# A change to a kernel

A Trainium2 kernel in raw Bass. Each change is traced through the code before it is run; then its result is given, and at the end why.

## The inputs

From the reference program:

~~~python
kernel_name = 'mk_audio_tower_d4_tok_aud1d512_r4_e3b573'
~~~

The reference program's inputs, by name, type and shape:

~~~text
x: float32 [64, 5000]
L0_tok_weight: float32 [16, 5000, 128]
L0_tok_bias: float32 [16, 128]
L0_tok_mask: float32 [5000, 128]
L0_attn_ln_gamma: float32 [128]
L0_attn_ln_beta: float32 [128]
L0_attn_W_in: float32 [256, 128]
L0_attn_conv_w: float32 [256, 1, 3]
L0_attn_A: float32 [256, 16]
L0_attn_D: float32 [256]
L0_attn_dt_W1: float32 [64, 256]
L0_attn_dt_b1: float32 [64]
L0_attn_dt_W2: float32 [256, 64]
L0_attn_dt_b2: float32 [256]
L0_attn_W_out: float32 [128, 256]
L0_ffn_switch_w: float32 [16, 128]
L0_ffn_switch_b: float32 [16]
L0_ffn_expert_w: float32 [16, 128, 128]
L0_ffn_expert_b: float32 [16, 128]
L1_attn_W_qkvb: float32 [1544, 128]
L1_attn_W_o: float32 [128, 512]
L1_attn_ln_g: float32 [128]
L1_attn_ln_b: float32 [128]
L1_ffn_router_w: float32 [128, 8]
L1_ffn_router_b: float32 [8]
L1_ffn_Wi: float32 [8, 128, 512]
L1_ffn_Wh: float32 [8, 128, 512]
L1_ffn_b: float32 [8, 512]
L1_ffn_Wo: float32 [8, 128, 128]
L1_ffn_bo: float32 [8, 128]
L2_attn_Wvqkn_w: float32 [392, 128]
L2_attn_Wvqkn_b: float32 [392]
L2_attn_out_w: float32 [128, 128]
L2_attn_out_b: float32 [128]
L2_ffn_W: float32 [8, 128, 128]
L3_attn_W_q: float32 [8, 128, 64]
L3_attn_W_k: float32 [8, 128, 64]
L3_attn_W_v: float32 [8, 128, 64]
L3_attn_W_o: float32 [8, 64, 128]
L3_ffn_gamma_norm: float32 [128]
L3_ffn_Wq_w: float32 [128, 16384]
L3_ffn_Wq_b: float32 [16384]
L3_ffn_Wkv_w: float32 [128, 2048]
L3_ffn_Wkv_b: float32 [2048]
L3_ffn_aw1_w: float32 [1024, 100]
L3_ffn_aw1_b: float32 [100]
L3_ffn_aw2_w: float32 [100, 100]
L3_ffn_aw2_b: float32 [100]
L3_ffn_wz_g1: float32 [16384]
L3_ffn_wz_w1: float32 [16384, 256]
L3_ffn_wz_b1: float32 [256]
L3_ffn_wz_g2: float32 [256]
L3_ffn_wz_w2: float32 [256, 128]
L3_ffn_wz_b2: float32 [128]
~~~

## The kernel

This version passes the check below. Parts that the changes do not touch are left out, as marked.

~~~python
from contextlib import ExitStack
import concourse.bass as bass
from concourse import mybir
F32 = mybir.dt.float32
ALU = mybir.AluOpType
ACT = mybir.ActivationFunctionType
AX = mybir.AxisListType.X
P = 128
ROWS, PLACES = 64, 16
TOKENS = ROWS * PLACES
TILES = TOKENS // P
HALF = 512
# ... lines 13 to 31 left out
    def sb(self, name, shape, stack=None, dt=F32):
        return (stack or self.stack).enter_context(self.nc.sbuf_tensor(name, shape, dt))
# ... lines 34 to 42 left out
def constants(c, pool, s_zero, s_ident):
    nc = c.nc
    nc.gpsimd.memset(c.ident[:, :], 0.0).then_inc(s_zero, 1)
    nc.gpsimd.memset(c.half_neg[:, :], -0.5).then_inc(s_zero, 1)
    pool.wait_ge(s_zero, 2)
    nc.gpsimd.affine_select(out=c.ident[:, :], in_=c.ident[:, :], compare_op=ALU.not_equal, fill=1.0,
                            base=0, pattern=[[-1, P]], channel_multiplier=1).then_inc(s_ident, 1)
# ... lines 50 to 94 left out
def token_embedding(c, A):
# ... lines 96 to 100 left out
    with ExitStack() as st:
# ... lines 102 to 114 left out
        def _(sp):
# ... lines 116 to 121 left out
            with sp.Fori(1, GENE_TILES // SLOTS) as it:
                for s in range(SLOTS):
                    sp.wait_ge(s_used, it * SLOTS + (s + 1 - SLOTS))
# ... lines 125 to 127 left out
        def _(dve):
            with dve.Fori(0, GENE_TILES // SLOTS) as it:
                for s in range(SLOTS):
                    dve.wait_ge(s_load[s], it * 16 + 16)
# ... lines 132 to 143 left out
        def _(pe):
# ... lines 145 to 155 left out
            with pe.Fori(1, GENE_TILES // SLOTS - 1) as it:
                for s in range(SLOTS):
                    pe.wait_ge(s_masked, it * SLOTS + (s + 1))
# ... lines 159 to 203 left out
def mamba(c, A):
    nc = c.nc
    at, n_cols = columns(MAMBA)
    with ExitStack() as st:
        W = c.sb("mamba_w", [P, n_cols], st)
        def w(name, rows=P):
            return W[0:rows, at[name][0]:at[name][1]]
# ... lines 211 to 243 left out
        def _(sp):
            sp.dma_start(W[:, :], A["mamba"]).then_inc(s["w"], 16)
# ... lines 246 to 258 left out
        def _(act):
# ... lines 260 to 289 left out
            nc.scalar.activation(outT[:, :], psO[:, :], ACT.Copy).then_inc(s["outT"], 1)
# ... lines 291 to 408 left out
def picked_experts(c, name, W_dram, cols, n_exp, routed):
# ... lines 410 to 412 left out
    with ExitStack() as st:
        W = c.sb(name + "_w", [P, n_cols], st)
        def w(part, rows=P):
            return W[0:rows, at[part][0]:at[part][1]]
        norm = Norm(c, name + "_n", st)
        X = c.sb(name + "_x", [P, TILES, P], st)
        XT = c.sb(name + "_xT", [P, TOKENS], st)
# ... lines 420 to 426 left out
        s = {k: c.sem(f"{name}_{k}") for k in ("w", "x", "xps", "xT", "out", "taken", "ord", "ones", "even", "odd",
                                               "folded")}
        if routed:
# ... lines 430 to 434 left out
            KT = c.sb(name + "_kT", [n_exp, TOKENS], st)
# ... lines 436 to 456 left out
        def _(sp):
            sp.dma_start(W[:, :], W_dram).then_inc(s["w"], 16)
# ... lines 459 to 469 left out
        def _(act):
            act.wait_ge(s["xps"], 1)
            nc.scalar.activation(XT[:, :], psT[:, :], ACT.Copy).then_inc(s["xT"], 1)
            if routed:
# ... lines 474 to 476 left out
                nc.scalar.activation(KT[:, :], psT[0:n_exp, :], ACT.Copy).then_inc(s["kT"], 1)
# ... lines 478 to 545 left out
        def _(pe):
# ... lines 547 to 555 left out
            transpose_tokens(c, psT, X).then_inc(s["xps"], 1)
            pe.wait_ge(s["w"], 16)
            pe.wait_ge(s["xT"], 1)
# ... lines 559 to 608 left out
def linear_attention(c, A):
    nc = c.nc
    at, n_cols = columns(LINEAR_COLS)
    with ExitStack() as st:
        W = c.sb("linear_w", [P, n_cols], st)
        def w(part):
            return W[:, at[part][0]:at[part][1]]
        norm = Norm(c, "linear_n", st)
        X = c.sb("linear_x", [P, TILES, P], st)
        XT = c.sb("linear_xT", [P, TOKENS], st)
# ... lines 619 to 631 left out
        def _(sp):
            sp.dma_start(W[:, :], A["linear"]).then_inc(s["w"], 16)
# ... lines 634 to 637 left out
        def _(act):
            act.wait_ge(s["xps"], 1)
            nc.scalar.activation(XT[:, :], psT[:, :], ACT.Copy).then_inc(s["xT"], 1)
# ... lines 641 to 680 left out
        def _(pe):
            mm = nc.tensor.matmul
            pe.wait_ge(s["x"], 1)
            transpose_tokens(c, psT, X).then_inc(s["xps"], 1)
            pe.wait_ge(s["w"], 16)
            pe.wait_ge(s["xT"], 1)
# ... lines 687 to 734 left out
def lay_causal(np, x, A):
    def heads(a):
        return np.transpose(a, (1, 0, 2)).reshape(P, CHEADS * CDIM)
# ... lines 738 to 741 left out
def causal_attention(c, A):
# ... lines 743 to 746 left out
    with ExitStack() as st:
        W = c.sb("causal_w", [P, n_cols], st)
        def w(part):
            return W[:, at[part][0]:at[part][1]]
        norm = Norm(c, "causal_n", st)
        X = c.sb("causal_x", [P, TILES, P], st)
        XT = c.sb("causal_xT", [P, TOKENS], st)
# ... lines 754 to 780 left out
        def _(sp):
            sp.dma_start(W[:, :], A["causal"]).then_inc(s["w"], 16)
# ... lines 783 to 791 left out
        def _(act):
            act.wait_ge(s["xps"], 1)
            nc.scalar.activation(XT[:, :], psT[:, :], ACT.Copy).then_inc(s["xT"], 1)
            for u in range(0, proj, 2):
                act.wait_ge(s["pps"], u + 1)
                nc.scalar.activation(projected(u), psS[:, u % 4, :], ACT.Copy).then_inc(s["pact"], 1)
# ... lines 798 to 848 left out
        def _(pe):
            mm = nc.tensor.matmul
            pe.wait_ge(s["x"], 1)
            transpose_tokens(c, psT, X).then_inc(s["xps"], 1)
            pe.wait_ge(s["w"], 16)
            pe.wait_ge(s["xT"], 1)
# ... lines 855 to 910 left out
TRACKS = MOE * PICKS
SPLIT = 3
GROUPS = 2
MEMBERS = MOE // GROUPS
# ... lines 915 to 919 left out
def lay_lstm(np, x, A):
# ... lines 921 to 926 left out
    col = np.arange(MEMBERS * PLACES)
# ... lines 928 to 939 left out
def lstm_experts(c, A):
    nc = c.nc
    at, n_cols = columns(LSTM_COLS)
    with ExitStack() as st:
        W = c.sb("lstm_w", [P, n_cols], st)
        def w(part, rows=P):
            return W[0:rows, at[part][0]:at[part][1]]
        def sb(name, shape, dt=F32):
            return c.sb("lstm_" + name, shape, st, dt)
        norm = Norm(c, "lstm_n", st)
        X, XT = sb("x", [P, TILES, P]), sb("xT", [P, TOKENS])
# ... lines 951 to 994 left out
        def _(sp):
            first = at["wi"][0]
            sp.dma_start(W[:, 0:first], A["lstm"][:, 0:first]).then_inc(s["w"], 16)
            sp.dma_start(W[:, first:], A["lstm"][:, first:]).then_inc(s["large"], 16)
# ... lines 999 to 1002 left out
        def _(pool):
            nc.gpsimd.memset(cell[:, :, :], 0.0).then_inc(s["zero"], 1)
            nc.gpsimd.memset(hT[:, :, :], 0.0).then_inc(s["zero"], 1)
            nc.gpsimd.tensor_copy(ident16[:, :], c.ident[0:TRACKS, 0:TRACKS]).then_inc(s["idb"], 1)
# ... lines 1007 to 1009 left out
            pool.wait_ge(s["xT"], 1)
# ... lines 1011 to 1033 left out
        def _(act):
            a = nc.scalar.activation
            act.wait_ge(s["xps"], 1)
            a(XT[:, :], psG[:, 0:2, :].rearrange("p a n -> p (a n)"), ACT.Copy).then_inc(s["xT"], 1)
            act.wait_ge(s["gap"], 1)
            a(ratio[:, 0, :], ratio[:, 1, :], ACT.Exp).then_inc(s["ratio"], 1)
            for r in range(TRACKS):
                act.wait_ge(s["bps"], 2 * r + 1)
                a(maskB[:, r, 0:HALF], psG[:, 2 * r % 4, :], ACT.Copy).then_inc(s["bact"], 1)
# ... lines 1043 to 1060 left out
        def _(dve):
# ... lines 1062 to 1105 left out
            dve.wait_ge(s["mps"], 1)
# ... lines 1107 to 1134 left out
        def _(pe):
            mm = nc.tensor.matmul
            tr = nc.tensor.transpose
# ... lines 1138 to 1140 left out
            ins.then_inc(s["xps"], 1)
            pe.wait_ge(s["w"], 16)
            pe.wait_ge(s["xT"], 1)
# ... lines 1144 to 1151 left out
            ins.then_inc(s["mps"], 1)
# ... lines 1153 to 1158 left out
            for i in range(TILES):
                for g in range(GROUPS):
                    first = (i * GROUPS + g) * TRACKS // GROUPS
# ... lines 1162 to 1179 left out
            def inputs(parity, g):
                bank = 2 * parity + g
# ... lines 1182 to 1194 left out
            def body(t, parity, first, last):
                for g in range(GROUPS):
                    pe.wait_ge(h_row[g], t + 1)
                    tr(psH[:, g, 0:P], hrow[:, g, :], c.ident[:, :]).then_inc(h_ps[g], 1)
# ... lines 1199 to 1231 left out
DHEADS, DDIM = 8, 64
ROLLS = 2
ZBUFS = 3
FEAT = 2 * DDIM
SEQ, BATCH = ROWS, PLACES
# ... lines 1237 to 1240 left out
CHAINS = 2
DMEMBERS = PAIRS // CHAINS
# ... lines 1243 to 1255 left out
def lay_delta(np, x, A):
# ... lines 1257 to 1267 left out
    A["delta"] = pack(np, DELTA_COLS, {
        "roll": rolled.reshape(-1, P).T, "sign": np.tile(sign, (P, 1)),
# ... lines 1270 to 1274 left out
def delta_attention(c, A):
    nc = c.nc
    at, n_cols = columns(DELTA_COLS)
    with ExitStack() as st:
        W = c.sb("delta_w", [P, n_cols], st)
        def w(part):
            return W[:, at[part][0]:at[part][1]]
        def sb(name, shape):
            return c.sb("delta_" + name, shape, st)
        n1, n2 = Norm(c, "delta_n1", st), Norm(c, "delta_n2", st)
        X = sb("x", [P, TILES, P])
        XT = sb("xT", [P, BATCH, SEQ])
# ... lines 1287 to 1302 left out
        psM = c.ps("delta_psM", [P, 2 * CHAINS, HALF], st)
# ... lines 1304 to 1315 left out
        def bank(h, k, chain):
# ... lines 1317 to 1351 left out
        def _(sp):
            first = at["roll"][0]
            sp.dma_start(W[:, 0:first], A["delta"][:, 0:first]).then_inc(s["w"], 16)
            sp.dma_start(W[:, first:], A["delta"][:, first:]).then_inc(s["roll"], 16)
        @block.gpsimd
        def _(pool):
# ... lines 1358 to 1368 left out
            def each(part, first=0):
                return w(part)[:, first:].unsqueeze(1).broadcast_to([P, PAIRS, SEQ - first])
# ... lines 1371 to 1384 left out
        def _(act):
            a = nc.scalar.activation
            act.wait_ge(s["xps"], 1)
            a(XT[:, :, :].rearrange("p b l -> p l b"),
              psGS[:, :, :].rearrange("p a k -> p (a k)").rearrange("p (l b) -> p l b", b=BATCH), ACT.Copy
              ).then_inc(s["xT"], 1)
# ... lines 1391 to 1402 left out
            for h in range(DHEADS):
                for k, (group, by) in enumerate(DSTEPS):
                    for chain in range(CHAINS):
                        if by == "scalar":
                            ready(act, h, k, chain)
                            a(mats[group][:, chain, :, :, :].rearrange("p n j t -> p (n j t)"),
                              bank(h, k, chain)[:, 0:len(group) * DMEMBERS * SEQ], ACT.Copy).then_inc(s["scalar"], 1)
                        fill(work, h, k * CHAINS + chain)
            for j in range(PAIRS):
                act.wait_ge(s["ops"], j + 1)
                a(OT[:, :, j * P:(j + 1) * P], psM[:, j % 2, :].rearrange("p (k t) -> p k t", t=P), ACT.Copy
                  ).then_inc(s["oT"], 1)
            act.wait_ge(s["aps"], 1)
            a(AT[:, :].rearrange("p (l b) -> p b l", b=BATCH),
              psGS[:, :, :].rearrange("p a k -> p (a k)").rearrange("p (b l) -> p b l", l=SEQ), ACT.Copy
              ).then_inc(s["aT"], 1)
        @block.vector
        def _(dve):
# ... lines 1421 to 1461 left out
            for h in range(DHEADS):
                for k, (group, by) in enumerate(DSTEPS):
                    for chain in range(CHAINS):
                        if by == "vector":
                            ready(dve, h, k, chain)
                            name, js = group[0], members(chain)
                            src = bank(h, k, chain)[:, 0:DMEMBERS * SEQ].rearrange("p (j t) -> p j t", t=SEQ)
# ... lines 1469 to 1471 left out
                            elif name == "O":
                                src = bank(h, k, chain)[:, 0:DMEMBERS * (DDIM + 1)].rearrange(
# ... lines 1474 to 1480 left out
                            else:
# ... lines 1482 to 1489 left out
                                v.tensor_copy(sumq[:, chain, jj:jj + 1],
                                              bank(h, k, chain)[:, DMEMBERS * SEQ:DMEMBERS * SEQ + 1])
# ... lines 1492 to 1507 left out
        def _(pe):
            mm = nc.tensor.matmul
            tr = nc.tensor.transpose
            xt = XT[:, :, :].rearrange("p b l -> p (b l)")
            gs = psGS[:, :, :].rearrange("p a k -> p (a k)")
            pe.wait_ge(s["x"], 1)
            for i in range(TILES):
                ins = tr(gs[:, i * P:(i + 1) * P], X[:, i, :], c.ident[:, :])
            ins.then_inc(s["xps"], 1)
            pe.wait_ge(s["w"], 16)
            pe.wait_ge(s["xT"], 1)
# ... lines 1519 to 1536 left out
            def project(h, u):
# ... lines 1538 to 1541 left out
                col = at["roll"][0] + ((kq * DHEADS + h) * (ROLLS + 1) + roll) * FEAT
                mm(psY[:, n % 2, :], W[:, col:col + FEAT], xt[:, half * HALF:(half + 1) * HALF],
# ... lines 1544 to 1560 left out
            for h in range(DHEADS):
                pe.wait_ge(s["lists"], 4 * h + 4)
                for k, (group, by) in enumerate(DSTEPS):
                    for chain in range(CHAINS):
# ... lines 1565 to 1573 left out
                        for i, name in enumerate(group):
                            left, right = OPERANDS[name]
                            for jj in range(DMEMBERS):
                                col = (i * DMEMBERS + jj) * width
                                for rows in lo_hi:
                                    j = chain * DMEMBERS + jj
                                    lhs, rhs = matrix(left, h, j, rows), matrix(right, h, j, rows)
                                    dst = bank(h, k, chain)[rows, col:col + width]
# ... lines 1582 to 1584 left out
                        if group[0] in QSUMS:
                            j = chain * DMEMBERS + QSUMS.index(group[0])
                            col = DMEMBERS * SEQ
                            for r in range(ROLLS):
                                for b, rows in enumerate(lo_hi):
                                    ins = mm(bank(h, k, chain)[rows, col:col + 1],
# ... lines 1591 to 1596 left out
            for j in range(PAIRS):
                if j >= 2:
                    pe.wait_ge(s["oT"], j - 1)
                flat = psM[:, j % 2, :]
                for k in range(4):
                    ins = tr(flat[:, k * P:(k + 1) * P],
                             O[:, j, 2 * k:2 * k + 2, :].rearrange("p h d -> p (h d)"), c.ident[:, :])
# ... lines 1604 to 1609 left out
                             OT[:, k, q * HALF:(q + 1) * HALF], start=k == 0, stop=k == 3)
            ins.then_inc(s["aps"], 1)
            pe.wait_ge(s["aT"], 1)
            for i in range(TILES):
                ins = tr(psY[:, i // 4, i % 4 * P:(i % 4 + 1) * P], AT[:, i * P:(i + 1) * P], c.ident[:, :])
            ins.then_inc(s["back"], 1)
GROUPS8, GHEADS, GDIM, LATENT = 8, 16, 128, 100
ZDIM = GROUPS8 * GHEADS * GDIM
FF2 = 2 * P
SPANS = P // 32
# ... lines 1620 to 1630 stand in the diff
    wk, wv = g["Wkv_w"][:, :GROUPS8 * GDIM], g["Wkv_w"][:, GROUPS8 * GDIM:]
    bk, bv = g["Wkv_b"][:GROUPS8 * GDIM].reshape(GROUPS8, GDIM), g["Wkv_b"][GROUPS8 * GDIM:].reshape(GROUPS8, GDIM)
    t = np.arange(P)
    row = t // PLACES
# ... lines 1635 to 1641 stand in the diff
        "parity_scaled": (row[:, None] % 2 == np.arange(2)).astype(np.float32) * np.float32(GDIM ** -0.5),
        "parity": (row[:, None] % 2 == np.arange(2)).astype(np.float32),
        "row": (row[:, None] == np.arange(2 * SPANS)).astype(np.float32),
        "same_row": (row[:, None] == row[None, :]).astype(np.float32),
        "one": np.ones((P, 1), np.float32),
        "w1_b": tiled(g["wz_b1"]), "g2": tiled(g["wz_g2"]),
        "w2": np.transpose(g["wz_w2"].reshape(2, P, P), (1, 0, 2)).reshape(P, 2 * P), "w2_b": tiled(g["wz_b2"])})
    per = []
    for i in range(GROUPS8):
# ... lines 1651 to 1657 stand in the diff
        GROUPS8, P, GHEADS * FF2)
def grouped_attention(c, A):
    nc = c.nc
    at, n_pre = columns(PRE_COLS)
    gat, n_group = columns(GROUP_COLS)
    outer = ExitStack()
    with outer:
        W = c.sb("g_pre", [P, n_pre], outer)
        def w(part, rows=P):
            return W[0:rows, at[part][0]:at[part][1]]
        XT = c.sb("g_xT", [P, TOKENS], outer)
        wS = c.sb("g_wS", [P, TILES, 2, LATENT], outer)
# ... lines 1670 to 1683 stand in the diff
            return c.sb("gc_" + name, shape, st)
        norm = Norm(c, "gc_n", st)
# ... lines 1686 to 1691 stand in the diff
        top, tot = sb("top", [P, TILES]), sb("tot", [P, TILES])
        topf, totf = sb("topf", [LATENT, ROWS]), sb("totf", [LATENT, ROWS])
        psT = c.ps("gc_psT", [P, TOKENS], st)
# ... lines 1695 to 1701 stand in the diff
        block = st.enter_context(nc.Block())
        @block.sync
        def _(sp):
            sp.dma_start(W[:, :], A["g_pre"]).then_inc(s["w"], 16)
            for gg in range(2):
                sp.dma_start(G[:, gg, :], A["g_qkv"][gg, :, :]).then_inc(s_g[gg], 16)
                sp.dma_start(W1[:, gg, :, :].rearrange("p h f -> p (h f)"), A["g_w1"][gg, :, :]).then_inc(s_w[gg], 16)
        @block.gpsimd
        def _(pool):
            nc.gpsimd.memset(wT[:, :, :, :], 0.0).then_inc(s["zero"], 1)
            norm.power(pool)
            pool.wait_ge(s["ss"], 1)
            nc.gpsimd.tensor_tensor(rn[:, :], ss[:, :], c.half_neg[:, 0:TILES], ALU.pow).then_inc(s["rn"], 1)
        @block.scalar
        def _(act):
            a = nc.scalar.activation
            act.wait_ge(s["xps"], 1)
            a(XT[:, :], psT[:, :], ACT.Copy).then_inc(s["xT"], 1)
            act.wait_ge(s["m_bias"], 1)
            act.wait_ge(s["a1ps"], 1)
            a(A1[:, :], psW[0:LATENT, :], ACT.Silu, bias=m[:, :]).then_inc(s["a1"], 1)
            act.wait_ge(s["wps"], 1)
            a(wl[:, :, :].rearrange("p b t -> p (b t)"), psT[0:LATENT, :], ACT.Identity, bias=w("aw2_b", LATENT)
              ).then_inc(s["lat"], 1)
            act.wait_ge(s["sub"], 1)
            a(tk[:, :, :], tk[:, :, :], ACT.Exp).then_inc(s["exp"], 1)
            act.wait_ge(s["sublat"], 1)
            a(wl[:, :, :], wl[:, :, :], ACT.Exp).then_inc(s["explat"], 1)
            act.wait_ge(s["copied"], 1)
            a(wS[:, :, 1, :], wcopy[:, :, :], ACT.Identity, scale=w("parity_scaled")[:, 1:2])
        @block.vector
        def _(dve):
# ... lines 1734 to 1737 left out
            o.after(v.tensor_tensor(sq[:, :, :], X[:, :, :], X[:, :, :], ALU.mult))
            o.after(v.tensor_reduce(ss[:, :], sq[:, :, :], AX, ALU.add))
            v.tensor_scalar_max(ss[:, :], ss[:, :], NORM_FLOOR ** 2).then_inc(s["ss"], 1)
            dve.wait_ge(s["w"], 16)
            dve.wait_ge(s["rn"], 1)
            for i in range(TILES):
                ins = v.tensor_scalar(X[:, i, :], X[:, i, :], rn[:, i:i + 1], float(P) ** 0.5, ALU.mult, ALU.mult)
            o.after(ins)
            v.tensor_tensor(X[:, :, :], X[:, :, :], w("gamma").unsqueeze(1).broadcast_to([P, TILES, P]), ALU.mult
                            ).then_inc(s["x"], 1)
# ... lines 1748 to 1753 stand in the diff
            o.after(v.tensor_reduce(top[:, :], tk[:, :, :], AX, ALU.max))
            v.tensor_tensor(tk[:, :, :], tk[:, :, :], top[:, :].unsqueeze(2).broadcast_to([P, TILES, LATENT]),
                            ALU.subtract).then_inc(s["sub"], 1)
            dve.wait_ge(s["lat"], 1)
# ... lines 1758 to 1763 stand in the diff
            o.after(v.tensor_scalar_mul(tot[:, :], tot[:, :], 0.5 / PLACES))
            v.tensor_tensor(tk[:, :, :], tk[:, :, :], tot[:, :].unsqueeze(2).broadcast_to([P, TILES, LATENT]),
                            ALU.mult).then_inc(s["p1"], 1)
            dve.wait_ge(s["explat"], 1)
            o.after(v.tensor_reduce(totf[:, :], wl[:, :, :], AX, ALU.add))
            o.after(v.reciprocal(totf[:, :], totf[:, :]))
            o.after(v.tensor_scalar_mul(totf[:, :], totf[:, :], 0.5 / LATENT))
            o.after(v.tensor_tensor(wl[:, :, :], wl[:, :, :],
                                    totf[:, :].unsqueeze(2).broadcast_to([LATENT, ROWS, PLACES]), ALU.mult))
            dve.wait_ge(s["p1ps"], 1)
            v.tensor_tensor(wl[:, :, :].rearrange("p b t -> p (b t)"), wl[:, :, :].rearrange("p b t -> p (b t)"),
                            psW[0:LATENT, :], ALU.add).then_inc(s["wl"], 1)
            dve.wait_ge(s["wl"], 1)
            dve.wait_ge(s["zero"], 1)
            for par in range(2):
                rows = wl[:, :, :].rearrange("p (n r) t -> p n r t", r=2)[:, :, par, :]
                v.tensor_copy(wT[:, par, :, :].rearrange("p (n r) t -> p n r t", r=2)[:, :, par, :], rows)
            dve.wait_ge(s["wlps"], 1)
            v.tensor_copy(wcopy[:, :, :], psX[:, :, :, 0:LATENT].rearrange("p a i l -> p (a i) l")
                          ).then_inc(s["copied"], 1)
            dve.wait_ge(s["copied"], 1)
            v.tensor_scalar_mul(wS[:, :, 0, :], wcopy[:, :, :], w("parity_scaled")[:, 0:1])
        @block.tensor
        def _(pe):
            mm, tr = nc.tensor.matmul, nc.tensor.transpose
            pe.wait_ge(s["w"], 16)
            for g in range(GROUPS8):
# ... lines 1791 to 1796 stand in the diff
            pe.wait_ge(s["m"], 1)
            pe.wait_ge(s["xT"], 1)
            for q in range(2):
# ... lines 1800 to 1805 stand in the diff
                   start=True, stop=True)
            for i in range(TILES):
                ins = mm(psX[:, i // 4, i % 4, 0:LATENT], A1[:, i * P:(i + 1) * P], w("aw2", LATENT),
                         start=True, stop=True)
            ins.then_inc(s["wps"], 1)
            pe.wait_ge(s["p1"], 1)
            for i in range(TILES):
                ins = tr(psW[0:LATENT, i * P:(i + 1) * P], tk[:, i, :], c.ident[:, :])
            ins.then_inc(s["p1ps"], 1)
            pe.wait_ge(s["wl"], 1)
            flat = wl[:, :, :].rearrange("p b t -> p (b t)")
# ... lines 1817 to 1834 stand in the diff
        top, tot = sb("top", [P, SPANS, 4]), sb("tot", [P, 2, SPANS, 4])
        PT = sb("pT", [LATENT, SPANS, 2, ROWCOLS])
        BT = sb("bT", [P, ROWCOLS])
        DD = sb("dd", [P, ROWCOLS])
        dred = sb("dred", [P, PLACES])
        zT = sb("zT", [P, GHEADS, 8, PLACES])
        psS = c.ps("gh_psS", [P, 4, HALF], st)
        psA = c.ps("gh_psA", [P, ROWCOLS], st)
        psR = c.ps("gh_psR", [P, 2, HALF], st)
        psH = c.ps("gh_psH", [P, HALF], st)
        names = ("kzero", "gzero", "round", "read", "aps", "aT", "sps", "max", "sub", "exp", "total", "inv", "norm", "vvps",
# ... lines 1846 to 1848 left out
        class Slot:
            def __init__(self, it, col):
                self.it, self.col = it, col
                known = isinstance(it, int)
                v = it * TURN + col if known else None
                self.opens = not known or v < UNITS
                self.mids = not known or 1 <= v <= UNITS
                self.closes = not known or 2 <= v
                self.later = not known or v >= 3
                self.preps = self.col % TILES == TILES - 1 and (not known or v < UNITS - 1)
                self.first = known and v == 0
# ... lines 1860 to 1866 stand in the diff
                return self.it * TURN + (self.col + k)
            def rounds(self, k):
                return self.it * (8 * TURN + 2 * PREP) + (self.base + k)
            def loads(self, k):
                n = self.col // TILES + k
                return n % 2, self.it * 16 + (n // 2 + 1) * 16
        def slots(eng, body):
            for col in range(2):
                body(Slot(0, col))
            with eng.Fori(0, UNITS // TURN - 1) as it:
                for col in range(2, TURN + 2):
                    body(Slot(it, col))
            for col in range(2, TURN + 2):
                body(Slot(UNITS // TURN - 1, col))
        def g(gg, part):
            return G[:, gg, gat[part][0]:gat[part][1]]
        @block.sync
        def _(sp):
            with sp.Fori(1, GROUPS8 // 2) as it:
                for gg in range(2):
                    sp.wait_ge(s["aps"], it * TURN + (gg * TILES + TILES - TURN))
                    sp.wait_ge(s["w1s"], it * 2 * W1_PARTS + (gg + 1 - 2) * W1_PARTS)
                    sp.dma_start(G[:, gg, :], A["g_qkv"][bass.ds(it * 2 + gg, 1), :, :].rearrange("a p n -> (a p) n")
                                 ).then_inc(s_g[gg], 16)
                    sp.wait_ge(s["hps"], it * TURN + (gg * TILES + TILES - TURN))
                    sp.dma_start(W1[:, gg, :, :].rearrange("p h f -> p (h f)"),
                                 A["g_w1"][bass.ds(it * 2 + gg, 1), :, :].rearrange("a p n -> (a p) n")
                                 ).then_inc(s_w[gg], 16)
        @block.gpsimd
        def _(pool):
            def scale_w1(gg, part):
                hh = slice(part * GHEADS // W1_PARTS, (part + 1) * GHEADS // W1_PARTS)
                nc.gpsimd.tensor_tensor(W1[:, gg, hh, :], W1[:, gg, hh, :],
                                        g(gg, "g1")[:, hh].unsqueeze(2).broadcast_to([P, GHEADS // W1_PARTS, FF2]),
                                        ALU.mult).then_inc(s["w1s"], 1)
            nc.gpsimd.memset(KT[:, :, :, :, :], 0.0).then_inc(s["kzero"], 1)
            nc.gpsimd.memset(hacc[:, :, :], 0.0).then_inc(s["gzero"], 1)
            nc.gpsimd.memset(dacc[:, :, :], 0.0).then_inc(s["gzero"], 1)
            def body(t):
                if t.first:
                    pool.wait_ge(s_g[0], 16)
                    pool.wait_ge(s_w[0], 16)
                    for part in range(W1_PARTS):
                        scale_w1(0, part)
                if t.opens:
                    pool.wait_ge(s["inv"], t.units(1))
                    b = t.col % 2
                    nc.gpsimd.tensor_tensor(PR[:, b, :, :, :], PR[:, b, :, :, :],
                                            tot[:, b, :, :].unsqueeze(3).broadcast_to([P, SPANS, 4, LATENT]),
                                            ALU.mult).then_inc(s["norm"], 1)
                part = t.tile - 3
                if 0 <= part < W1_PARTS and (not isinstance(t.it, int) or t.it * TURN + t.col < UNITS - TILES):
                    gg, loads = t.loads(1)
                    pool.wait_ge(s_g[gg], loads)
                    pool.wait_ge(s_w[gg], loads)
                    scale_w1(gg, part)
            slots(pool, body)
        @block.scalar
        def _(act):
            a = nc.scalar.activation
            def rounds(t, k, n, put):
                for r in range(n):
                    act.wait_ge(s["round"], t.rounds(k + r + 1))
                    put(r, psR[:, r % 2, :]).then_inc(s["read"], 1)
            def prep(t, k, gg):
                def put(r, bank):
                    q = r % 2
                    half = slice(q * HALF, (q + 1) * HALF)
                    if r < 2:
                        pairs = slice(q * ROWS // 4, (q + 1) * ROWS // 4)
                        rows = bank.rearrange("p (n r t) -> p n r t", r=2, t=PLACES)
                        for par in range(2):
                            ins = a(KT[:, par, pairs, par, :], rows[:, :, par, :], ACT.Identity, bias=g(gg, "bk"))
                        return ins
# ... lines 1941 to 1949 stand in the diff
                    return ins
                rounds(t, k, PREP, put)
            def body(t):
                if t.first:
                    act.wait_ge(s["kzero"], 1)
                    prep(t, -PREP, 0)
                k = 0
                if t.opens:
                    rounds(t, 0, ROUNDS, lambda r, bank: a(
                        QT[:, 4 * r:4 * r + 4, :].rearrange("p h t -> p (h t)"), bank, ACT.Copy))
                    k += ROUNDS
                if t.preps:
                    prep(t, k, 1 - t.group)
                    k += PREP
                if t.mids:
                    rounds(t, k, SPANS, lambda r, bank: a(
                        PT[:, r, :, :].rearrange("p a b -> p (a b)"), bank[0:LATENT, :], ACT.Copy))
                    act.wait_ge(s["bps"], t.units(0))
                    a(BT[:, :], psA[:, :], ACT.Copy).then_inc(s["bT"], 1)
                if t.opens:
                    act.wait_ge(s["sub"], t.units(1))
                    b = t.col % 2
                    a(PR[:, b, :, :, :], PR[:, b, :, :, :], ACT.Exp).then_inc(s["exp"], 1)
                if t.mids:
                    act.wait_ge(s["zps"], t.units(0))
                    for q in (0, 1):
                        ins = a(zT[:, :, 2 * q:2 * q + 2, :].rearrange("p h r t -> p r h t"),
                                psS[:, q, :].rearrange("p (r h t) -> p r h t", r=2, h=GHEADS), ACT.Copy)
                    ins.then_inc(s["zact"], 1)
            slots(act, body)
        @block.vector
        def _(dve):
            v = nc.vector
            def body(t):
                b = t.col % 2
                if t.opens:
# ... lines 1986 to 1992 stand in the diff
                    v.tensor_reduce(top[:, :, :], sc, AX, ALU.max).then_inc(s["max"], 1)
                if t.mids:
                    dve.wait_ge(s["vvps"], t.units(0))
                    v.tensor_tensor(VV[:, :], psA[:, 0:P], w("same_row"), ALU.mult).then_inc(s["vv"], 1)
                if t.opens:
                    dve.wait_ge(s["max"], t.units(1))
                    v.tensor_tensor(PR[:, b, :, :, :], sc,
                                    top[:, :, :].unsqueeze(3).broadcast_to([P, SPANS, 4, LATENT]), ALU.subtract
                                    ).then_inc(s["sub"], 1)
# ... lines 2002 to 2005 left out
                if t.closes:
                    dve.wait_ge(s["hps"], t.units(-1))
                    v.tensor_tensor(hacc[:, t.out_tile, :], hacc[:, t.out_tile, :], psH[:, 0:FF2], ALU.add
                                    ).then_inc(s["h"], 1)
                if t.mids:
                    dve.wait_ge(s["zps"], t.units(0))
                    for q in (2, 3):
                        ins = v.tensor_copy(zT[:, :, 2 * q:2 * q + 2, :].rearrange("p h r t -> p r h t"),
                                            psS[:, q, :].rearrange("p (r h t) -> p r h t", r=2, h=GHEADS))
# ... lines 2015 to 2021 left out
                    v.tensor_tensor(dacc[:, t.mid_tile, :], dacc[:, t.mid_tile, :], dred[:, :], ALU.add)
# ... lines 2023 to 2025 left out
        def _(pe):
            mm, tr = nc.tensor.matmul, nc.tensor.transpose
            keys = KT[:, :, :, :, :].rearrange("p a n r t -> p a (n r t)")
            def round_(t, k, r, put, first=False):
                if not (first and r < 2):
                    pe.wait_ge(s["read"], t.rounds(k + r - 1))
                put(r, psR[:, r % 2, :]).then_inc(s["round"], 1)
            def prep(t, k, gg, loads):
                pe.wait_ge(s_g[gg], loads)
                def put(r, bank):
                    q = r % 2
# ... lines 2037 to 2054 stand in the diff
            def body(t):
                pieces = [3, 3, 2, 3, 2, 3]
                done = [0]
                def out_heads():
                    if not t.closes:
                        return
                    if done[0] == 0:
                        pe.wait_ge(s["zact"], t.units(-1))
                        pe.wait_ge(s["zdve"], t.units(-1))
                        if t.later:
                            pe.wait_ge(s["h"], t.units(-2))
                        if t.out_tile == 0:
                            n = (t.col - 2) // TILES + 1
                            pe.wait_ge(s["w1s"], t.it * 2 * W1_PARTS + n * W1_PARTS)
                    for h in range(done[0], done[0] + pieces[0]):
                        ins = mm(psH[:, 0:FF2], zT[:, h, :, :].rearrange("p r t -> p (r t)"),
                                 W1[:, t.out_group, h, :], start=h == 0, stop=h == GHEADS - 1)
# ... lines 2072 to 2074 left out
                if t.first:
                    prep(t, -PREP, 0, 16)
                k = 0
                if t.opens:
                    if t.tile == 0:
                        gg, loads = t.loads(0)
                        pe.wait_ge(s_g[gg], loads)
                    def queries(r, bank):
                        for h in range(4):
                            lo = gat["q"][0] + (4 * r + h) * GDIM
                            ins = mm(bank[:, h * P:(h + 1) * P], G[:, t.group, lo:lo + GDIM],
                                     XT[:, t.tile * P:(t.tile + 1) * P], start=True, stop=True)
# ... lines 2087 to 2091 left out
                if t.opens:
                    pe.wait_ge(s["read"], t.rounds(ROUNDS))
                    if t.closes:
                        pe.wait_ge(s["cread"], t.units(-1))
                    for par in range(2):
                        for q in range(SPANS):
                            lo, row = t.tile * P + q * 32, 2 * q + par
                            ins = mm(psA[q * 32:(q + 1) * 32, :],
                                     keys[:, par, lo:lo + 32],
                                     QT[:, :, row * PLACES:(row + 1) * PLACES], start=par == 0, stop=par == 1)
                    ins.then_inc(s["aps"], 1)
                out_heads()
                if t.opens:
                    pe.wait_ge(s["aT"], t.units(1))
                    for hh in range(HALVES8):
                        for q in range(SPANS):
                            span = slice(q * 32, (q + 1) * 32)
                            ins = mm(psS[:, q, hh * 2 * LATENT:(hh + 1) * 2 * LATENT], AT[span, hh * P:(hh + 1) * P],
                                     wS[span, t.tile, :, :].rearrange("p r l -> p (r l)"), start=True, stop=True)
                    ins.then_inc(s["sps"], 1)
                if t.preps:
                    gg, loads = t.loads(1)
                    prep(t, k, gg, loads)
                    k += PREP
                if t.mids:
                    if t.closes:
                        pe.wait_ge(s["cread"], t.units(-1))
                    mm(psA[:, 0:P], VT[:, t.mid_group, t.mid_tile * P:(t.mid_tile + 1) * P],
                       VT[:, t.mid_group, t.mid_tile * P:(t.mid_tile + 1) * P], start=True, stop=True
                       ).then_inc(s["vvps"], 1)
                    pe.wait_ge(s["norm"], t.units(0))
                    def turned(q, bank):
                        for j in range(4):
                            par, hh = j // 2, j % 2
                            ins = tr(bank[0:LATENT, j * P:(j + 1) * P], PR[:, (t.col - 1) % 2, q, 2 * hh + par, :],
                                     c.ident[:, :])
# ... lines 2128 to 2136 left out
                if t.mids:
                    pe.wait_ge(s["read"], t.rounds(k + SPANS))
                    pe.wait_ge(s["vv"], t.units(0))
                    cols = wT[:, :, :, :].rearrange("p r b t -> p r (b t)")
                    for par in range(2):
                        for q in range(SPANS):
                            lo = t.mid_tile * P + q * 32
                            ins = mm(psA[q * 32:(q + 1) * 32, :], cols[:, par, lo:lo + 32], PT[:, q, par, :],
                                     start=par == 0, stop=par == 1)
                    ins.then_inc(s["bps"], 1)
                out_heads()
                if t.mids:
                    pe.wait_ge(s["bT"], t.units(0))
                    if t.opens:
                        pe.wait_ge(s["sub"], t.units(1))
                    for par in range(2):
                        for q in range(SPANS):
                            span = slice(q * 32, (q + 1) * 32)
                            ins = mm(psS[:, q, par * ROWCOLS:(par + 1) * ROWCOLS],
                                     V[span, t.mid_group, t.mid_tile, par, :], BT[span, :], start=True, stop=True)
# ... lines 2157 to 2159 left out
def project_out(c, w, hacc, dacc):
    nc = c.nc
    with ExitStack() as st:
        def sb(name, shape):
            return c.sb("go_" + name, shape, st)
        E = sb("e", [P, TILES, 2 * SPANS, PLACES])
        n2, rz, ss, rh = (sb(n, [P, TILES]) for n in ("n2", "rz", "ss", "rh"))
# ... lines 2167 to 2172 left out
        names = ("e", "n2ps", "n2", "rz", "pre", "h1", "ss", "rh", "h1n", "tps", "hT", "ops", "sum", "silu", "ord")
# ... lines 2174 to 2176 left out
        def _(pool):
            pool.wait_ge(s["n2"], 1)
            nc.gpsimd.tensor_tensor(rz[:, :], n2[:, :], c.half_neg[:, 0:TILES], ALU.pow).then_inc(s["rz"], 1)
            pool.wait_ge(s["ss"], 1)
            nc.gpsimd.tensor_tensor(rh[:, :], ss[:, :], c.half_neg[:, 0:TILES], ALU.pow).then_inc(s["rh"], 1)
        @block.scalar
        def _(act):
            a = nc.scalar.activation
            act.wait_ge(s["pre"], 1)
            a(h1[:, :, :], hacc[:, :, :], ACT.Silu).then_inc(s["h1"], 1)
            act.wait_ge(s["tps"], 1)
            a(hT[:, :, :], psT[:, :, :], ACT.Copy).then_inc(s["hT"], 1)
# ... lines 2189 to 2191 left out
        def _(dve):
            v = nc.vector
            o = Order(dve, s["ord"])
            for i in range(TILES):
                ins = v.tensor_tensor(E[:, i, :, :], dacc[:, i, :].unsqueeze(1).broadcast_to([P, 2 * SPANS, PLACES]),
# ... lines 2197 to 2201 left out
            for i in range(TILES):
                ins = v.tensor_scalar(hacc[:, i, :], hacc[:, i, :], rz[:, i:i + 1], float(ZDIM) ** 0.5,
                                      ALU.mult, ALU.mult)
            o.after(ins)
            v.tensor_tensor(hacc[:, :, :], hacc[:, :, :], w("w1_b").unsqueeze(1).broadcast_to([P, TILES, FF2]),
# ... lines 2207 to 2209 left out
            o.after(v.tensor_reduce(ss[:, :], sq[:, :, :], AX, ALU.add))
            v.tensor_scalar_max(ss[:, :], ss[:, :], NORM_FLOOR ** 2).then_inc(s["ss"], 1)
# ... lines 2212 to 2224 left out
        def _(pe):
            mm, tr = nc.tensor.matmul, nc.tensor.transpose
# ... lines 2227 to 2232 left out
            for k in range(2):
                for i in range(TILES):
                    ins = tr(psT[:, k, i * P:(i + 1) * P], h1[:, i, k * P:(k + 1) * P], c.ident[:, :])
# ... lines 2236 to 2242 left out
def build(nc, A, out):
    layers = [token_embedding, mamba, switch_experts, delta_attention, lstm_experts, linear_attention,
              binned_experts, causal_attention, grouped_attention]
    with ExitStack() as stack:
        c = Chip(nc, stack)
        c.H = c.sb("stream", [P, TILES, P])
        c.ident = c.sb("ident", [P, P])
# ... lines 2250 to 2256 left out
def lay_out(x):
    import numpy as np
    A = {}
    w = np.transpose(x["L0_tok_weight"], (1, 0, 2)).reshape(GENES, EMB)
    A["genes"] = np.concatenate([w, x["L0_tok_mask"], np.transpose(x["x"])], axis=1).reshape(
        GENE_TILES, GENE_P, EMB_ROW)
    A["tok_bias"] = x["L0_tok_bias"].reshape(1, EMB)
# ... lines 2264 to 2273 left out
    A = {k: nc.dram_tensor("in_" + k, list(a.shape), F32, kind="ExternalInput").ap() for k, a in arrays.items()}
# ... lines 2275 to 2279 left out
~~~

## The check

Each version is built for the chip and then run in the instruction-level simulator with its race detector on. The run must end, and the outputs must be finite and agree with the reference within bounds. A version can fail by a data race, a semaphore race, a deadlock, NaN or inf, wrong values, a read of memory that it has not written, or a refusal by the build. The simulator fills memory that was never written with NaN and refuses most reads of bytes that still belong to an earlier tile. The race detector takes semaphore waits and drains, with what follows from them, as order. Queue order serves between TensorE's matmuls and transposes, except in the row-tile case below; on another engine it does not order a compute instruction's write after an earlier compute instruction's read, whatever the distance. It also counts as data races, when nothing orders them, two engines on one PSUM bank and 32-partition quadrant, reads included; two matmuls from different row tiles of one tiling mode into one bank and quadrant; and two Pool instructions in which different Q7 cores both read or both write the same 16 partitions, the cores being counted from each operand's start partition. A wait on an engine's compute instruction covers its earlier compute instructions. Most reads of SBUF or PSUM bytes last written under another tensor's name are refused, padding included.

## Change 1, to the kernel above

~~~diff
--- before.py
+++ after.py
@@ -1620,11 +1620,11 @@
 ROUNDS = GHEADS // 4
 HALVES8 = GHEADS * PLACES // P
 NORM_FLOOR = 1e-12
-PRE_COLS = [("gamma", P), ("wk", GROUPS8 * P), ("bk", GROUPS8), ("aw1", GROUPS8 * LATENT), ("aw1_b", 1),
+PRE_COLS = [("gamma", P), ("wk", GROUPS8 * P), ("bk", GROUPS8), ("bq", GROUPS8 * GHEADS), ("aw1", GROUPS8 * LATENT), ("aw1_b", 1),
             ("aw2", LATENT), ("aw2_b", 1), ("aw2_row", LATENT), ("parity_scaled", 2), ("parity", 2), ("same_row", P),
             ("row", 2 * SPANS),
             ("one", 1), ("w1_b", FF2), ("g2", FF2), ("w2", 2 * P), ("w2_b", P)]
-GROUP_COLS = [("q", GHEADS * GDIM), ("k", GDIM), ("v", GDIM), ("bq", GHEADS), ("bk", 1), ("bv", 1),
+GROUP_COLS = [("q", GHEADS * GDIM), ("k", GDIM), ("v", GDIM), ("bk", 1), ("bv", 1),
               ("g1", GHEADS)]
 def lay_grouped(np, x, A):
     g = {k[len("L3_ffn_"):]: v for k, v in x.items() if k.startswith("L3_ffn_")}
@@ -1635,7 +1635,7 @@
     def tiled(a):
         return np.tile(a, (P, 1))
     A["g_pre"] = pack(np, PRE_COLS, {
-        "gamma": tiled(g["gamma_norm"]), "bk": bk.T,
+        "gamma": tiled(g["gamma_norm"]), "bk": bk.T, "bq": g["Wq_b"].reshape(GROUPS8 * GHEADS, GDIM).T,
         "wk": np.transpose(wk.reshape(P, GROUPS8, GDIM), (2, 1, 0)).reshape(GDIM, GROUPS8 * P),
         "aw1": np.transpose(g["aw1_w"].reshape(GROUPS8, GDIM, LATENT), (1, 0, 2)).reshape(P, -1),
         "aw1_b": g["aw1_b"], "aw2": g["aw2_w"], "aw2_b": g["aw2_b"], "aw2_row": tiled(g["aw2_b"]),
@@ -1651,7 +1651,7 @@
         cols = slice(i * GHEADS * GDIM, (i + 1) * GHEADS * GDIM)
         per.append(pack(np, GROUP_COLS, {
             "q": g["Wq_w"][:, cols], "k": wk[:, i * GDIM:(i + 1) * GDIM], "v": wv[:, i * GDIM:(i + 1) * GDIM],
-            "bq": g["Wq_b"][cols].reshape(GHEADS, GDIM).T, "bk": bk[i], "bv": bv[i],
+            "bk": bk[i], "bv": bv[i],
             "g1": g["wz_g1"][cols].reshape(GHEADS, GDIM).T}))
     A["g_qkv"] = np.stack(per)
     A["g_w1"] = np.transpose(g["wz_w1"].reshape(GROUPS8, GHEADS, GDIM, FF2), (0, 2, 1, 3)).reshape(
@@ -1670,14 +1670,15 @@
         wT = c.sb("g_wT", [LATENT, 2, ROWS, PLACES], outer)
         hacc = c.sb("g_hacc", [P, TILES, FF2], outer)
         dacc = c.sb("g_dacc", [P, TILES, PLACES], outer)
+        bqk = c.sb("g_bqk", [P, TILES, GROUPS8 * GHEADS], outer)
         G = c.sb("gh_qkv", [P, 2, n_group], outer)
         W1 = c.sb("gh_w1", [P, 2, GHEADS, FF2], outer)
         s_g = [c.sem(f"gh_qkv{i}") for i in range(2)]
         s_w = [c.sem(f"gh_w1_{i}") for i in range(2)]
-        compress(c, A, W, w, XT, wS, wT, G, W1, s_g, s_w)
-        heads(c, A, w, gat, G, W1, s_g, s_w, XT, wS, wT, hacc, dacc)
+        compress(c, A, W, w, XT, wS, wT, bqk, G, W1, s_g, s_w)
+        heads(c, A, w, gat, G, W1, s_g, s_w, XT, wS, wT, bqk, hacc, dacc)
         project_out(c, w, hacc, dacc)
-def compress(c, A, W, w, XT, wS, wT, G, W1, s_g, s_w):
+def compress(c, A, W, w, XT, wS, wT, bqk, G, W1, s_g, s_w):
     nc = c.nc
     with ExitStack() as st:
         def sb(name, shape):
@@ -1686,6 +1687,7 @@
         X, sq = sb("x", [P, TILES, P]), sb("sq", [P, TILES, P])
         ss, rn = sb("ss", [P, TILES]), sb("rn", [P, TILES])
         M, m = sb("m", [P, LATENT]), sb("m_bias", [LATENT, 1])
+        kbq, kbq_b = sb("kbq", [P, GROUPS8 * GHEADS]), sb("kbq_b", [P, GROUPS8 * GHEADS])
         wcopy = sb("wcopy", [P, TILES, LATENT])
         A1 = sb("a1", [LATENT, TOKENS])
         wl, tk = sb("wl", [LATENT, ROWS, PLACES]), sb("tk", [P, TILES, LATENT])
@@ -1695,7 +1697,7 @@
         psM = c.ps("gc_psM", [P, 2, HALF], st)
         psW = c.ps("gc_psW", [P, TOKENS], st)
         psX = c.ps("gc_psX", [P, 2, 4, P], st)
-        names = ("w", "x", "ss", "rn", "xps", "xT", "mps", "m", "m_bias", "a1ps", "a1", "copied", "wps", "tok", "sub",
+        names = ("w", "x", "ss", "rn", "xps", "xT", "mps", "m", "m_bias", "kbq", "bqkps", "a1ps", "a1", "copied", "wps", "tok", "sub",
                  "exp",
                  "p1", "p1ps", "wl", "wlps", "lat", "sublat", "explat", "ord", "zero")
         s = {k: c.sem("gc_" + k) for k in names}
@@ -1748,6 +1750,8 @@
             dve.wait_ge(s["mps"], 1)
             v.tensor_copy(M[:, :], psM[:, 0, 0:LATENT]).then_inc(s["m"], 1)
             v.tensor_tensor(m[:, :], psM[0:LATENT, 1, 0:1], w("aw1_b", LATENT), ALU.add).then_inc(s["m_bias"], 1)
+            v.tensor_copy(kbq[:, :], psM[:, 0, P:2 * P])
+            v.tensor_copy(kbq_b[:, :], psM[:, 1, P:2 * P]).then_inc(s["kbq"], 1)
             dve.wait_ge(s["wps"], 1)
             o.after(v.tensor_tensor(tk[:, :, :], psX[:, :, :, 0:LATENT].rearrange("p a i l -> p (a i) l"),
                                     w("aw2_row").unsqueeze(1).broadcast_to([P, TILES, LATENT]), ALU.add))
@@ -1758,6 +1762,9 @@
             o.after(v.tensor_reduce(topf[:, :], wl[:, :, :], AX, ALU.max))
             v.tensor_tensor(wl[:, :, :], wl[:, :, :], topf[:, :].unsqueeze(2).broadcast_to([LATENT, ROWS, PLACES]),
                             ALU.subtract).then_inc(s["sublat"], 1)
+            dve.wait_ge(s["bqkps"], 1)
+            v.tensor_tensor(bqk[:, :, :], psM[:, :, :].rearrange("p a (i n) -> p (a i) n", n=P),
+                            kbq_b[:, :].unsqueeze(1).broadcast_to([P, TILES, P]), ALU.add)
             dve.wait_ge(s["exp"], 1)
             o.after(v.tensor_reduce(tot[:, :], tk[:, :, :], AX, ALU.add))
             o.after(v.reciprocal(tot[:, :], tot[:, :]))
@@ -1791,6 +1798,11 @@
                 aw1 = w("aw1")[:, g * LATENT:(g + 1) * LATENT]
                 mm(psM[:, 0, 0:LATENT], w("wk")[:, g * P:(g + 1) * P], aw1, start=g == 0, stop=g == GROUPS8 - 1)
                 ins = mm(psM[0:LATENT, 1, 0:1], aw1, w("bk")[:, g:g + 1], start=g == 0, stop=g == GROUPS8 - 1)
+            for g in range(GROUPS8):
+                heads_of = slice(P + g * GHEADS, P + (g + 1) * GHEADS)
+                bq = w("bq")[:, g * GHEADS:(g + 1) * GHEADS]
+                mm(psM[:, 0, heads_of], w("wk")[:, g * P:(g + 1) * P], bq, start=True, stop=True)
+                ins = mm(psM[:, 1, heads_of], w("bk")[:, g:g + 1].broadcast_to([P, P]), bq, start=True, stop=True)
             ins.then_inc(s["mps"], 1)
             pe.wait_ge(s["x"], 1)
             transpose_tokens(c, psT, X).then_inc(s["xps"], 1)
@@ -1800,6 +1812,11 @@
                 ins = mm(psW[0:LATENT, q * HALF:(q + 1) * HALF], M[:, :], XT[:, q * HALF:(q + 1) * HALF],
                          start=True, stop=True)
             ins.then_inc(s["a1ps"], 1)
+            pe.wait_ge(s["kbq"], 1)
+            for i in range(TILES):
+                ins = mm(psM[:, i // 4, i % 4 * P:(i % 4 + 1) * P], XT[:, i * P:(i + 1) * P], kbq[:, :],
+                         start=True, stop=True)
+            ins.then_inc(s["bqkps"], 1)
             pe.wait_ge(s["a1"], 1)
             for q in range(2):
                 mm(psT[0:LATENT, q * HALF:(q + 1) * HALF], w("aw2", LATENT), A1[:, q * HALF:(q + 1) * HALF],
@@ -1817,18 +1834,17 @@
             for i in range(TILES):
                 ins = tr(psX[:, i // 4, i % 4, 0:LATENT], flat[:, i * P:(i + 1) * P], c.ident[0:LATENT, 0:LATENT])
             ins.then_inc(s["wlps"], 1)
-def heads(c, A, w, gat, G, W1, s_g, s_w, XT, wS, wT, hacc, dacc):
+def heads(c, A, w, gat, G, W1, s_g, s_w, XT, wS, wT, bqk, hacc, dacc):
     nc = c.nc
     UNITS, TURN = GROUPS8 * TILES, 2 * TILES
     ROWCOLS = GHEADS * PLACES
-    PREP = 8
+    PREP = 6
     W1_PARTS = 4
     with ExitStack() as st:
         def sb(name, shape):
             return c.sb("gh_" + name, shape, st)
         KT, VT = sb("kT", [P, 2, ROWS // 2, 2, PLACES]), sb("vT", [P, 2, TOKENS])
         V, VV = sb("v", [P, 2, TILES, 2, GDIM]), sb("vv", [P, P])
-        bqk = sb("bqk", [P, TILES, GHEADS])
         QT = sb("qT", [P, GHEADS, P])
         AT = sb("aT", [P, ROWCOLS])
         PR = sb("p", [P, 2, SPANS, 4, LATENT])
@@ -1860,7 +1876,7 @@
                 self.tile, self.group = col % TILES, col // TILES % 2
                 self.mid_tile, self.mid_group = (col - 1) % TILES, (col - 1) // TILES % 2
                 self.out_tile, self.out_group = (col - 2) % TILES, (col - 2) // TILES % 2
-                self.base = PREP if self.first else 8 * col + 4 + PREP * (col // TILES)
+                self.base = PREP if self.first else 8 * col + PREP - 4 + PREP * (col // TILES)
                 if known and v == UNITS:
                     self.base -= PREP
             def units(self, k):
@@ -1941,9 +1957,6 @@
                     if r < 4:
                         return a(VT[:, gg, half], bank, ACT.Identity, bias=g(gg, "bv"))
                     tiles = slice(q * TILES // 2, (q + 1) * TILES // 2)
-                    if r < 6:
-                        return a(bqk[:, tiles, :].rearrange("p i h -> p (i h)"), bank[:, 0:TILES // 2 * GHEADS],
-                                 ACT.Copy)
                     for par in range(2):
                         ins = a(V[:, gg, tiles, par, :], bank.rearrange("p (i d) -> p i d", d=GDIM), ACT.Identity,
                                 scale=w("parity")[:, par:par + 1])
@@ -1986,7 +1999,8 @@
                     dve.wait_ge(s["aps"], t.units(1))
                     v.tensor_tensor(AT[:, :].rearrange("p (h t) -> p h t", t=PLACES),
                                     psA[:, :].rearrange("p (h t) -> p h t", t=PLACES),
-                                    bqk[:, t.tile, :].unsqueeze(2).broadcast_to([P, GHEADS, PLACES]), ALU.add
+                                    bqk[:, t.tile, bass.ds((t.it * 2 + t.col // TILES) * GHEADS, GHEADS)]
+                                    .unsqueeze(2).broadcast_to([P, GHEADS, PLACES]), ALU.add
                                     ).then_inc(s["aT"], 1)
                     sc = psS[:, :, 0:4 * LATENT].rearrange("p q (x l) -> p q x l", l=LATENT)
                     dve.wait_ge(s["sps"], t.units(1))
@@ -2037,18 +2051,11 @@
                     half = slice(q * HALF, (q + 1) * HALF)
                     if r < 4:
                         return mm(bank, g(gg, "kv"[r // 2]), XT[:, half], start=True, stop=True)
-                    if r == 6:
+                    if r == 4:
                         pe.wait_ge(s["read"], t.rounds(k + 4))
-                    if r == 4:
-                        pe.wait_ge(s["read"], t.rounds(k + 3))
                     for j in range(TILES // 2):
                         i = q * TILES // 2 + j
-                        if r < 6:
-                            for par in range(2):
-                                ins = mm(bank[:, j * GHEADS:(j + 1) * GHEADS], keys[:, par, i * P:(i + 1) * P],
-                                         g(gg, "bq"), start=par == 0, stop=par == 1)
-                        else:
-                            ins = tr(bank[:, j * P:(j + 1) * P], VT[:, gg, i * P:(i + 1) * P], c.ident[:, :])
+                        ins = tr(bank[:, j * P:(j + 1) * P], VT[:, gg, i * P:(i + 1) * P], c.ident[:, :])
                     return ins
                 for r in range(PREP):
                     round_(t, k, r, put, first=t.first)
~~~

### Trace

1. The diff in order.
   - `PRE_COLS` gains `("bq", 128)`; `GROUP_COLS` loses `("bq", 16)`.
   - `lay_grouped` packs all of `Wq_b` into `g_pre` and none into `g_qkv`.
   - `bqk` becomes an outer tensor `g_bqk` [P, 8, 128], passed to `compress` and `heads`.
   - `compress` adds `kbq`, `kbq_b` [P, 128] and semaphores `kbq`, `bqkps`.
   - DVE adds two copies from `psM` and one add into `bqk`.
   - PE adds 16 small matmuls before `mps` and 8 into `psM` after `a1ps`.
   - `heads` has `PREP` 6, a new `base`, no local `bqk`, no ACT or PE rounds for it, and a `bass.ds` index in the DVE add into `AT`.

2. Host layout. The new part is `g["Wq_b"].reshape(GROUPS8 * GHEADS, GDIM).T`, so column g*16+h holds the 128 values of head h of group g. The old `g["Wq_b"][cols].reshape(GHEADS, GDIM).T` gave the same column within group g. The values are unchanged. `n_pre` and `n_group` come from `columns`, so the DMAs follow.

3. Space. Outer growth is 4096 B for `bqk` and 512 B for `g_pre`, less 128 B in `G`. `heads` gives back 512 B and `compress` adds 1024 B. In `heads` the outer tensors come to about 96 KB and the local ones to about 74 KB, well below the roughly 208 KiB that the Trainium skill's SBUF page gives as usable on trn2. PSUM in `compress` is unchanged at `psT` 2, `psM` 2, `psW` 2 and `psX` 2 banks.

4. Do the new matmuls before `mps` damage the first two sums? The first loop ends with `stop=g == GROUPS8 - 1`, both groups complete. Then `mm(psM[:, 0, heads_of], ..., start=True, stop=True)` writes columns 128–143 for g=0, 176–191 for g=3, and 240–255 for g=7. The Trainium skill's PSUM page says a `first_mm` matmul clears bits over its bank and quadrants, not data. Columns 0–99 of bank 0 and column 0 of bank 1 keep their finished sums, and nothing accumulates onto them later.

5. Values. For bank 0, out[c, h] = sum over d of wk[c, g, d] * bq[d, h]. For bank 1, the stationary operand is `w("bk")[:, g:g+1].broadcast_to([P, P])`, so every partition gets bk_g · bq_h. The old term was (XT wk + bk) · bq per key token. The new one is XT · `kbq` + `kbq_b`, the same by associativity. The old `bqk` was unscaled, as is the new. A zero-step free dimension in a read is an ordinary step and count pair, and both operands are fp32 in SBUF, written by the DMA behind `pe.wait_ge(s["w"], 16)`.

6. `mps` and the DVE copies. `ins` is now the g=7 matmul of the second loop. The matmul completions are in program order by the skill, so `mps` covers all 32. DVE waits for it, copies M, computes m, then `v.tensor_copy(kbq...)` without an increment and `v.tensor_copy(kbq_b...)` with `kbq`. Could PE read a partial `kbq`? A wait on the second copy covers the first under the check's rule. That gap closes.

7. `psM` reuse. PE waits `kbq` >= 1 before writing `psM[:, i // 4, i % 4 * P ...]`: i=0 is bank 0 columns 0–127, i=3 is bank 0 columns 384–511, i=7 is bank 1 columns 384–511. All four DVE reads of `psM` precede the `kbq` increment. `XT` is ready through the earlier `xT` wait. ACT meanwhile reads `psW`, other banks.

8. The DVE add. `dve.wait_ge(s["bqkps"], 1)` precedes reading `psM` and `kbq_b`. Is `kbq_b` ordered, given that the skill denies same-engine safety without a wait? DVE `kbq` increment, PE wait, PE `bqkps` increment, DVE wait: a chain exists. One tensor input is in PSUM, one in SBUF. Eight blocks of 128 fill all of `bqk`, with index a*4+i equal to the tile.

9. Cycle? PE needs `kbq`, which needs only `mps`, and DVE's earlier work there needs `w` and `rn`. DVE at `bqkps` has already passed `wps` and `lat`, which lie after `bqkps` in PE order. PE needs `a1` between them, from ACT, which waits `m_bias` and `a1ps`. Nothing circular.

10. Visibility of `bqk` in `heads`. The write has no increment. The following `o.after(v.tensor_reduce(tot...))` waits on a later DVE instruction, which covers it. The reader in `heads` is also DVE. Ordered.

11. Round counts. Prologue 6, slot 0 has 4, so slot 1 starts at 10; `8 * 1 + 6 - 4` = 10. Slot 7: 52+6-4 = 56+2 = 58; actual 6+4+6*8 = 58. Correcting the first figure, 8*7 is 56. Slot 8 adds 8+6: 72; the formula gives 64+2+6 = 72. Slot 17 at it=0: 136+2+12 = 150; slot 1 at it=1 would be 140+10 = 150. Slot v=64: 3*140+128+2+12-6 = 556; actual 6+256+252+42 = 556. All groups are 6 or 4 rounds, so bank `r % 2` keeps alternating.

12. Prep order. PE r=0,1 K, r=2,3 V, r=4,5 transposes. At r=4 it waits `read` >= rounds(k+4), four ACT reads, so both `VT` halves are written. ACT r=4 gives q=0, tiles 0–3, and r=5 gives tiles 4–7, matching PE. The removed wait at k+3 guarded the removed `keys` reads. The remaining `keys` reads at `aps` come after `pe.wait_ge(s["read"], t.rounds(ROUNDS))`, later than every prep read. ACT overwrites `KT` only after PE's prep round, issued after the slot's `aps` matmuls.

13. Slot release of `G`. SP waits `aps` at the group's eighth unit; queries, prep matmuls and bias reads all precede it. No remaining `"bq"` read of `G` exists.

14. Dynamic index `(t.it * 2 + t.col // TILES) * GHEADS`: slot 0 gives 0; it=0, col 8 gives 16; it=2, col 17 gives 6*16 = 96, ending at 112; it=3, col 15 gives 112, ending at 128. In bounds and equal to group v//8. Columns 16 and 17 at it=3 do not open. After `t.tile` drops a dimension the shape is [P, 16], then [P, 16, 16]. How the builder takes `bass.ds` of a plain int, or a product of a sum, is not printed.

15. Two more semaphores; whether `c.sem` frees them lies in omitted lines, so the total cannot be formed.

16. Forecast. No printed line shows a fault. The riskiest new access is PE rewriting `psM` while DVE still holds results there, closed by `pe.wait_ge(s["kbq"], 1)`; next is the `PREP` arithmetic, which matches at 10, 72, 150 and 556. What remains is builder acceptance of the indexed operand and semaphore count. A pass is expected.

Verdict before the run: it passes the check (chance of passing: 85 in 100).

### Result

The version passed the check. It also gave the right result on a Trainium2 chip.

## Why change 1 passed

A near version was refused by the build:

~~~text
ValueError: I-8205 (InstTensorTensor): ins[0], tensor 'gc_psM', is in PSUM, which the Pool engine (nc.gpsimd) cannot read or write, and the compiler refuses it. Issue this instruction on nc.vector or nc.scalar, or give it a tensor in SBUF
  line 2262, in build: layer(c, A)
  line 1678, in grouped_attention: compress(c, A, W, w, XT, wS, wT, bqk, G, W1, s_g, s_w)
  line 1711, in compress: @block.gpsimd
  line 1718, in _: nc.gpsimd.tensor_tensor(bqk[:, :, :], psM[:, :, :].rearrange("p a (i n) -> p (a i) n", n=P),
~~~

From that version to this one:

~~~diff
--- before.py
+++ after.py
@@ -1698,5 +1698,5 @@
         psW = c.ps("gc_psW", [P, TOKENS], st)
         psX = c.ps("gc_psX", [P, 2, 4, P], st)
-        names = ("w", "x", "ss", "rn", "xps", "xT", "mps", "m", "m_bias", "kbq", "bqkps", "bqk", "a1ps", "a1", "copied", "wps", "tok", "sub",
+        names = ("w", "x", "ss", "rn", "xps", "xT", "mps", "m", "m_bias", "kbq", "bqkps", "a1ps", "a1", "copied", "wps", "tok", "sub",
                  "exp",
                  "p1", "p1ps", "wl", "wlps", "lat", "sublat", "explat", "ord", "zero")
@@ -1715,8 +1715,4 @@
             pool.wait_ge(s["ss"], 1)
             nc.gpsimd.tensor_tensor(rn[:, :], ss[:, :], c.half_neg[:, 0:TILES], ALU.pow).then_inc(s["rn"], 1)
-            pool.wait_ge(s["bqkps"], 1)
-            nc.gpsimd.tensor_tensor(bqk[:, :, :], psM[:, :, :].rearrange("p a (i n) -> p (a i) n", n=P),
-                                    kbq_b[:, :].unsqueeze(1).broadcast_to([P, TILES, P]), ALU.add
-                                    ).then_inc(s["bqk"], 1)
         @block.scalar
         def _(act):
@@ -1767,4 +1763,7 @@
             v.tensor_tensor(wl[:, :, :], wl[:, :, :], topf[:, :].unsqueeze(2).broadcast_to([LATENT, ROWS, PLACES]),
                             ALU.subtract).then_inc(s["sublat"], 1)
+            dve.wait_ge(s["bqkps"], 1)
+            v.tensor_tensor(bqk[:, :, :], psM[:, :, :].rearrange("p a (i n) -> p (a i) n", n=P),
+                            kbq_b[:, :].unsqueeze(1).broadcast_to([P, TILES, P]), ALU.add)
             dve.wait_ge(s["exp"], 1)
             o.after(v.tensor_reduce(tot[:, :], tk[:, :, :], AX, ALU.add))
@@ -1878,5 +1877,5 @@
                 self.mid_tile, self.mid_group = (col - 1) % TILES, (col - 1) // TILES % 2
                 self.out_tile, self.out_group = (col - 2) % TILES, (col - 2) // TILES % 2
-                self.base = PREP if self.first else 8 * col + 4 + PREP * (col // TILES)
+                self.base = PREP if self.first else 8 * col + PREP - 4 + PREP * (col // TILES)
                 if known and v == UNITS:
                     self.base -= PREP
~~~

The fragile place is the add that fills `bqk` from `psM`. The Pool engine cannot read PSUM, a rule stated by both the build message and the Trainium skill's PSUM page. The near version issued `nc.gpsimd.tensor_tensor(bqk[:, :, :], psM[:, :, :]...`, and the message names exactly that operand: `ins[0], tensor 'gc_psM', is in PSUM`. This version issues the add as `v.tensor_tensor(bqk[:, :, :], psM...)` behind `dve.wait_ge(s["bqkps"], 1)`. It has one PSUM and one SBUF tensor input, which VectorE may take. PE overwrites the first sums in `psM` only after `pe.wait_ge(s["kbq"], 1)`, so DVE has read them by then.

The same step also corrects `self.base` to `8 * col + PREP - 4 + PREP * (col // TILES)`. With `PREP = 6`, the prologue's 6 rounds and slot 0's 4 put slot 1 at 10, which the new line gives. The near version's `8 * col + 4` gives 12, two rounds too many in the waits on `round` and `read`. What that would have done is not run, because the build stopped first.

The trace in hindsight. The forecast was right. Step 8 put the add on DVE with one PSUM input and found its semaphore chain; step 11 settled the round counts. Recounting gives 10, 58, 72, 150 and 556, the last being 6+256+252+42. One slip in step 11: "52+6-4 = 56+2 = 58", whereas 52+6-4 is 54 and the right sum is 56+2; its next sentence partly corrects this. Step 16 named the `psM` rewrite as riskiest and did not name Pool's ban on PSUM. Step 10 leans on `o.after`, whose body is left out. Step 14 left builder acceptance of `bass.ds` open and step 15 the semaphore count; the result settles both for this build.

To carry over. When a change adds an elementwise step on a matmul result, check that its engine can read PSUM. When it shortens a repeated round sequence, recount every base offset derived from that length at the first, a middle and the last slot.
